# A change to a kernel

A Trainium2 kernel in raw Bass. Each change is traced through the code before it is run; then its result is given, and at the end why.

## The inputs

From the reference program:

~~~python
kernel_name = 'mk_flamingo_gated_d1_seqx_r4_0bcec6'
~~~

The reference program's inputs, by name, type and shape:

~~~text
x: float32 [2, 512, 1024]
ctx_4096: float32 [2, 1024, 1024]
g_xattn: float32 [1]
g_ffn: float32 [1]
L0_xattn_x1_scale: float32 [1]
L0_xattn_x1_zp: float32 [1]
L0_xattn_x2_scale: float32 [1]
L0_xattn_x2_zp: float32 [1]
L0_ffn_W_base: float32 [1024, 1024]
L0_ffn_b_base: float32 [1024]
L0_ffn_W_gate: float32 [8, 1024]
L0_ffn_W_thr: float32 [1024]
L0_ffn_b_thr: float32 [1]
L0_ffn_A_w: float32 [8, 16, 1024]
L0_ffn_B_w: float32 [8, 1024, 16]
~~~

## The kernel

This version passes the check below.

~~~python
from contextlib import ExitStack
import concourse.bass as bass
from concourse import mybir
F32 = mybir.dt.float32
F32R = mybir.dt.float32r
BF16 = mybir.dt.bfloat16
FP16 = mybir.dt.float16
ALU = mybir.AluOpType
ACT = mybir.ActivationFunctionType
AX = mybir.AxisListType
P = 128
ROUND = 12582912.0
QMAX = 255.0
CENTRE = 128.0
EPS = 1e-5
SCALING = 2.0
MAX_THRESHOLD = 0.125
def gated_block(nc, x, ctx_in, g_x, g_f, x1_scale, x1_zp, x2_scale, x2_zp,
                W_base, b_base, W_gate, W_thr, b_thr, A_w, B_w, out):
    B, S, D = x.shape
    O = W_base.shape[0]
    E, R, _ = A_w.shape
    assert E * R == P and O == D
    KT = D // P
    MT = S // P
    T = B * MT
    H = 512
    NH = D // H
    KH = KT // NH
    CPH = KT // 2
    CPB = NH * CPH
    G = P + E + 1
    GP = G + G % 2
    WC = GP + O
    NP = 3
    step = -(-WC // (2 * NP)) * 2
    piece = [(i * step, min((i + 1) * step, WC)) for i in range(NP)]
    outp = [(max(GP - a, 0), max(a - GP, 0), b - max(a, GP)) for a, b in piece]
    NS = 6
    NW = 3
    A1_AFTER = 3
    WH = O // P // NH
    chunks = [("ctx", c) for c in range(CPB)] + [("A", 0), ("gates", 0)]
    chunks += [("W", o) for o in range(O // P)] + [("B", 0)]
    chunks += [("ctx", c) for c in range(CPB, B * CPB)]
    slot_of = {key: n % NS for n, key in enumerate(chunks)}
    turn_of = {key: n // NS + 1 for n, key in enumerate(chunks)}
    early = [("A", 0, 0), ("A", 0, 1), ("gates", 0, 0)] + [("W", o, i) for o in range(2) for i in range(NH)]
    late = [("W", o, i) for o in range(2, O // P) for i in range(NH)] + [("B", 0, 0), ("B", 0, 1)]
    flips = [("q1", t) for t in range(MT)] + [("rows", 0), ("cols", 0, 0), ("cols", 0, 1)] + early
    flips += [("ln", 0, 0), ("ln", 0, 1)] + late[:3]
    for t in range(T):
        if t == A1_AFTER:
            flips += [("rows", 1), ("cols", 1, 0), ("cols", 1, 1)]
        if t == 0:
            flips += late[3:12]
        if t + 1 < T:
            flips += [("ln", t + 1, 0), ("ln", t + 1, 1)]
        flips += [("hw", t, 0)]
        if t == 0:
            flips += late[12:]
        if t + 2 == A1_AFTER:
            flips += [("q1", MT), ("q1", MT + 1)]
        if t + 1 == A1_AFTER:
            flips += [("q1", MT + 2), ("q1", MT + 3)]
    flip_no = {key: n for n, key in enumerate(flips)}
    flip_bank_of, before_in_bank, last_in_bank = {}, {}, {}
    n_alternate = 0
    for n, key in enumerate(flips):
        if key in early:
            i = (5, 0, 7, 6, 5, 0, 6)[early.index(key)]
        elif key in late:
            i = (5, 3, 7, 4, 5, 3, 4, 5, 3, 4, 5, 3, 4, 5)[late.index(key)]
        elif key[0] == "q1" and key[1] >= MT:
            i = (1, 2, 5, 4)[key[1] - MT]
        else:
            i = 6 + n_alternate % 2
            n_alternate += 1
        flip_bank_of[key] = i
        before_in_bank[key] = last_in_bank.get(i)
        last_in_bank[i] = key
    copies = [k for k in flips if k[0] == "q1"]
    col_sums = [k for k in flips if k[0] == "cols"]
    reads = [k for k in flips if k[0] not in ("q1", "cols")]
    split_keys = [k for k in reads if k[0] != "rows"]
    copy_no = {key: n for n, key in enumerate(copies)}
    read_no = {key: n for n, key in enumerate(reads)}
    split_no = {key: n for n, key in enumerate(split_keys)}
    col_adds = [(0, 0, 1), (0, 1, 1), (0, 0, 2), (0, 0, 3), (0, 1, 2), (0, 1, 3)]
    col_adds += [(1, 1, 0), (1, 1, 1), (1, 1, 2), (1, 0, 0), (1, 1, 3), (1, 0, 1), (1, 0, 2), (1, 0, 3)]
    own_col_adds = [(0, 0, 0), (0, 1, 0)]
    works = [("q", t) for t in range(MT)] + [("n", 0), ("n", 1), ("n", 2), ("q", MT), ("q", MT + 1), ("n", 3)]
    works += [("q", MT + 2), ("q", MT + 3)] + [("n", t) for t in range(MT, T)]
    work_no = {key: n for n, key in enumerate(works)}
    es = ExitStack()
    with es:
        def sb(name, shape, dt=F32):
            return es.enter_context(nc.sbuf_tensor(name, shape, dt))
        def sem(name):
            return es.enter_context(nc.semaphore(name))
        xs = sb("xs", [P, T, D])
        q2 = sb("q2", [P, KT, D], BF16)
        ring = sb("ring", [P, NS, 2 * H])
        work = sb("work", [P, NW, D])
        q1 = sb("q1", [P, 2, D], BF16)
        q1T = sb("q1T", [P, KT, S], BF16)
        WTh = sb("WTh", [P, KT, WC], F32R)
        WTl = sb("WTl", [P, KT, WC], F32R)
        BTh = sb("BTh", [P, O], F32R)
        BTl = sb("BTl", [P, O], F32R)
        lnTh = sb("lnTh", [P, 2, D], F32R)
        lnTl = sb("lnTl", [P, 2, D], F32R)
        hw = sb("hw", [P, P])
        hwTh = sb("hwTh", [P, P], F32R)
        hwTl = sb("hwTl", [P, P], F32R)
        colbc = sb("colbc", [P, D])
        tb = sb("tb", [P, O])
        idf = sb("idf", [P, P])
        idb = sb("idb", [P, P], BF16)
        ones_b = sb("ones_b", [P, P], BF16)
        ones_h = sb("ones_h", [P, P], FP16)
        colacc = sb("colacc", [P, NH, H], FP16)
        mhalf = sb("mhalf", [P, 1])
        prm = sb("prm", [P, 8])
        con = sb("con", [P, 16])
        st = sb("st", [P, 2, T, 2, 6])
        mv = sb("mv", [P, 2, T, 2])
        cf = sb("cf", [P, 2, T, 5])
        rt = sb("rt", [P, T])
        gt = sb("gt", [P, 2, 64])
        bank = [es.enter_context(nc.psum_tensor(f"bank{i}", [P, H], F32)) for i in range(8)]
        S1, Z1, S2, Z2, GX, GF, BT_ = [prm[:, i:i + 1] for i in range(7)]
        (R1, R2, TGX, TGF, SS, CA, D1, D1C, RROW, BROW, NBT, Z1D, D2) = [con[:, i:i + 1] for i in range(13)]
        s_scales = sem("s_scales")
        s_param = sem("s_param")
        s_recip = sem("s_recip")
        s_bias = sem("s_bias")
        x_loaded = [sem(f"x_loaded{t}") for t in range(T)]
        slot_loaded = [sem(f"slot_loaded{s}") for s in range(NS)]
        s_ident = sem("s_ident")
        pool_step = sem("pool_step")
        dve_step = sem("dve_step")
        act_step = sem("act_step")
        s_tanh = sem("s_tanh")
        s_const = sem("s_const")
        bias_scaled = sem("bias_scaled")
        moments = [sem("ln1_moments"), sem("ln2_moments")]
        coefs = [sem("ln1_coefs"), sem("ln2_coefs")]
        q1_affine = sem("q1_affine")
        q1_ready = sem("q1_ready")
        ctx_affine = sem("ctx_affine")
        q2_ready = sem("q2_ready")
        flipped = sem("flipped")
        flip_hi = sem("flip_hi")
        col_added = sem("col_added")
        flip_read = sem("flip_read")
        q1T_copied = sem("q1T_copied")
        prod_ready = sem("prod_ready")
        x1_part = sem("x1_part")
        cols_scaled = sem("cols_scaled")
        cols_added = sem("cols_added")
        row_added = sem("row_added")
        ln_ready = sem("ln_ready")
        g_ready = sem("g_ready")
        max_ready = sem("max_ready")
        exp_ready = sem("exp_ready")
        hw_ready = sem("hw_ready")
        b_regrouped = sem("b_regrouped")
        base_part = sem("base_part")
        xb_ready = sem("xb_ready")
        out_part = sem("out_part")
        gates_loaded = sem("gates_loaded")
        s_stored = sem("s_stored")
        block = es.enter_context(nc.Block())
        def source(key):
            kind, n = key
            dst = ring[:, slot_of[key], :]
            if kind == "ctx":
                b, h, k2 = n // CPB, n % CPB // CPH, n % CPH
                src = ctx_in[b, 2 * k2 * P:2 * (k2 + 1) * P, h * H:(h + 1) * H].rearrange("(k p) n -> p k n", p=P)
                return dst.rearrange("p (k n) -> p k n", k=2), src
            if kind == "A":
                return dst, A_w.rearrange("e r d -> (e r) d")
            if kind == "W":
                return dst, W_base[n * P:(n + 1) * P, :]
            if kind == "B":
                return (dst.rearrange("p (e c) -> p e c", e=E),
                        B_w.rearrange("e (p j) r -> p e (j r)", p=P))
        @block.sync
        def _(sp):
            def load_x(t):
                b, m = t // MT, t % MT
                sp.dma_start(xs[:, t, :], x[b, m * P:(m + 1) * P, :]).then_inc(x_loaded[t], 16)
            def load(n):
                key = chunks[n]
                if n >= NS:
                    old = chunks[n - NS]
                    if old[0] == "ctx":
                        sp.wait_ge(q2_ready, old[1] + 1)
                    elif old[0] == "B":
                        sp.wait_ge(b_regrouped, 1)
                    else:
                        last = (old[0], old[1], 0 if old[0] == "gates" else 1)
                        sp.wait_ge(flipped, flip_no[last] + 1)
                s = slot_of[key]
                if key[0] == "gates":
                    sp.dma_start(ring[0:E, s, :], W_gate).then_inc(slot_loaded[s], 16)
                    sp.dma_start(ring[E:E + 1, s, :], W_thr.rearrange("(a d) -> a d", a=1)).then_inc(gates_loaded, 16)
                else:
                    dst, src = source(key)
                    sp.dma_start(dst, src).then_inc(slot_loaded[s], 16)
            load_x(0)
            load_x(1)
            for i, p in enumerate((x1_scale, x2_scale)):
                sp.dma_start(prm[:, 2 * i:2 * i + 1], p.rearrange("(a d) -> a d", a=1).to_broadcast([P, 1])
                             ).then_inc(s_scales, 16)
            for t in range(2, MT):
                load_x(t)
            for i, p in enumerate((g_x, g_f, b_thr)):
                sp.dma_start(prm[:, 4 + i:5 + i], p.rearrange("(a d) -> a d", a=1).to_broadcast([P, 1])
                             ).then_inc(s_param, 16)
            n_first = len(chunks) - CPB
            for n in range(n_first):
                if n == CPB + NS:
                    for t in range(MT, T):
                        load_x(t)
                if n == CPB:
                    sp.dma_start(tb[:, :], b_base.rearrange("(a d) -> a d", a=1).to_broadcast([P, O])).then_inc(s_bias, 16)
                load(n)
            for n in range(n_first, len(chunks)):
                load(n)
            for t in range(T):
                b, m = t // MT, t % MT
                if t < T - 1:
                    sp.wait_ge(out_part, NP * (t + 1))
                    sp.dma_start(out[b, m * P:(m + 1) * P, :], xs[:, t, :]).then_inc(s_stored, 16)
                else:
                    for i, (_, c, n) in enumerate(outp):
                        sp.wait_ge(out_part, NP * t + i + 1)
                        sp.dma_start(out[b, m * P:(m + 1) * P, c:c + n], xs[:, t, c:c + n]).then_inc(s_stored, 16)
            sp.wait_ge(s_stored, 16 * (T - 1 + NP))
        def arrived(eng, key):
            eng.wait_ge(slot_loaded[slot_of[key]], 16 * turn_of[key])
        def split_views(key):
            kind, n, i = key
            src = bank[flip_bank_of[key]]
            if kind == "hw":
                return src[:, 0:P], hwTh[:, :], hwTl[:, :]
            if kind == "ln":
                j = n % 2
                cols = slice(i * H, (i + 1) * H)
                return src[:, :], lnTh[:, j, cols], lnTl[:, j, cols]
            if kind == "B":
                v = [t_[:, :].rearrange("k (p j) -> k j p", j=8)[:, 4 * i:4 * i + 4, :] for t_ in (BTh, BTl)]
                return src[:, :].rearrange("k (j p) -> k j p", j=4), v[0], v[1]
            if kind == "gates":
                s = src[:, 0:KT * 16].rearrange("p (k c) -> p k c", k=KT)[:, :, 0:E + 1]
                return s, WTh[:, :, P:G], WTl[:, :, P:G]
            c0 = 0 if kind == "A" else GP + n * P
            s = src[:, :].rearrange("p (k c) -> p k c", k=KH)
            return s, WTh[:, i * KH:(i + 1) * KH, c0:c0 + P], WTl[:, i * KH:(i + 1) * KH, c0:c0 + P]
        def prod_bank(h, m):
            return ((3, 4, 5, 0), (1, 2, 3, 4))[h][m]
        @block.gpsimd
        def _(pool):
            n_step = [0]
            def link(ins):
                n_step[0] += 1
                ins.then_inc(pool_step, 1)
                pool.wait_ge(pool_step, n_step[0])
            link(nc.gpsimd.memset(idf[:, :], 0.0))
            link(nc.gpsimd.affine_select(out=idf[:, :], in_=idf[:, :], compare_op=ALU.not_equal, fill=1.0,
                                         base=0, pattern=[[-1, P]], channel_multiplier=1))
            nc.gpsimd.tensor_copy(idb[:, :], idf[:, :]).then_inc(s_ident, 1)
            nc.gpsimd.memset(ones_b[:, :], 1.0).then_inc(s_ident, 1)
            nc.gpsimd.memset(ones_h[:, :], 1.0).then_inc(s_ident, 1)
            link(nc.gpsimd.memset(mhalf[:, :], -0.5))
            if GP > G:
                nc.gpsimd.memset(WTh[:, :, G:GP].bitcast(F32), 0.0).then_inc(s_ident, 1)
                nc.gpsimd.memset(WTl[:, :, G:GP].bitcast(F32), 0.0).then_inc(s_ident, 1)
            def ln_coefs(i, t):
                pool.wait_ge(moments[i], t + 1)
                mean, var = mv[:, i, t, 0:1], mv[:, i, t, 1:2]
                ve, y, c, scale, bias = [cf[:, i, t, n:n + 1] for n in range(5)]
                link(nc.gpsimd.tensor_scalar(ve, var, EPS, None, ALU.add))
                link(nc.gpsimd.tensor_tensor(scale if i else y, ve, mhalf[:, :], ALU.pow))
                if i == 0:
                    link(nc.gpsimd.tensor_tensor(scale, y, R1, ALU.mult))
                    link(nc.gpsimd.tensor_tensor(c, mean, scale, ALU.mult))
                    nc.gpsimd.tensor_tensor(bias, Z1, c, ALU.subtract).then_inc(coefs[i], 1)
                else:
                    link(nc.gpsimd.tensor_tensor(c, mean, scale, ALU.mult))
                    nc.gpsimd.tensor_scalar(bias, c, -1.0, None, ALU.mult).then_inc(coefs[i], 1)
            n_add = [0]
            def sum_k(c):
                b, h, k2 = c // CPB, c % CPB // CPH, c % CPH
                pool.wait_ge(q2_ready, c + 1)
                tiles = [q2[:, 2 * k2 + i, h * H:(h + 1) * H] for i in range(2)]
                if k2 == 0:
                    nc.gpsimd.tensor_tensor(colacc[:, h, :], tiles[0], tiles[1], ALU.add).then_inc(col_added, 1)
                    n_add[0] += 1
                else:
                    for tile in tiles:
                        pool.wait_ge(col_added, n_add[0])
                        nc.gpsimd.tensor_tensor(colacc[:, h, :], colacc[:, h, :], tile, ALU.add).then_inc(col_added, 1)
                        n_add[0] += 1
            def add_columns(batch):
                pool.wait_ge(q1_affine, (batch + 1) * MT)
                for b, h, m in [c for c in col_adds if c[0] == batch]:
                    pool.wait_ge(cols_scaled, col_sums.index(("cols", b, h)) + 1)
                    if h == 0:
                        pool.wait_ge(x1_part, b * NH * MT + m + 1)
                    part = xs[:, b * MT + m, h * H:(h + 1) * H]
                    nc.gpsimd.tensor_tensor(part, part, colbc[:, h * H:(h + 1) * H], ALU.add).then_inc(cols_added, 1)
                    if (b, h, m) in ((0, 0, 2), (1, 1, 3)):
                        ln_coefs(1, b * MT)
            def add_bias(t):
                pool.wait_ge(row_added, t + 1)
                nc.gpsimd.tensor_tensor(xs[:, t, :], xs[:, t, :], tb[:, :], ALU.add).then_inc(xb_ready, 1)
            pool.wait_ge(s_scales, 4 * 16)
            pool.wait_ge(s_recip, 1)
            for m in range(MT):
                ln_coefs(0, m)
            for c in range(CPH):
                sum_k(c)
            add_columns(0)
            ln_coefs(1, 1)
            ln_coefs(1, 2)
            ln_coefs(0, MT)
            ln_coefs(0, MT + 1)
            pool.wait_ge(bias_scaled, 1)
            for t in range(T):
                if t == A1_AFTER:
                    add_columns(1)
                    for m in range(MT + 1, T):
                        ln_coefs(1, m)
                add_bias(t)
                if t == 0:
                    ln_coefs(1, 3)
                    ln_coefs(0, MT + 2)
                if t + 2 == A1_AFTER:
                    ln_coefs(0, MT + 3)
                    for c in range(CPB, CPB + 2):
                        sum_k(c)
                if t + 1 == A1_AFTER:
                    for c in range(CPB + 2, 2 * CPB):
                        sum_k(c)
        @block.scalar
        def _(act):
            for i, p in enumerate((x1_zp, x2_zp)):
                act.dma_start(prm[:, 2 * i + 1:2 * i + 2], p.rearrange("(a d) -> a d", a=1).to_broadcast([P, 1])
                              ).then_inc(s_scales, 16)
            def work_free(key):
                n = work_no[key]
                if n >= NW:
                    kind, t = works[n - NW]
                    if kind == "q":
                        act.wait_ge(q1_ready, t + 1)
                    else:
                        act.wait_ge(flipped, flip_no["ln", t, 1] + 1)
                return work[:, n % NW, :]
            def affine_q1(t):
                w = work_free(("q", t))
                act.wait_ge(coefs[0], t + 1)
                nc.scalar.activation(w, xs[:, t, :], ACT.Identity, bias=cf[:, 0, t, 4:5],
                                     scale=cf[:, 0, t, 3:4]).then_inc(q1_affine, 1)
            def affine_ctx(c):
                arrived(act, ("ctx", c))
                s = ring[:, slot_of["ctx", c], :]
                nc.scalar.activation(s, s, ACT.Identity, bias=Z2, scale=R2).then_inc(ctx_affine, 1)
            def add_row_term(t):
                if t % MT == 0:
                    act.wait_ge(flip_read, read_no["rows", t // MT] + 1)
                act.wait_ge(ln_ready, t + 1)
                nc.scalar.activation(xs[:, t, :], xs[:, t, :], ACT.Identity, bias=rt[:, t:t + 1],
                                     scale=1.0).then_inc(row_added, 1)
            def copy_q1T(t):
                m = t % MT
                act.wait_ge(flipped, flip_no["q1", t] + 1)
                if t >= MT and m == 0:
                    act.wait_ge(prod_ready, NH * MT)
                nc.scalar.copy(q1T[:, :, m * P:(m + 1) * P],
                               bank[flip_bank_of["q1", t]][:, :].bitcast(BF16).rearrange("p (k c) -> p k c", k=KT)
                               ).then_inc(q1T_copied, 1)
            def scale_columns(b, h):
                act.wait_ge(flipped, flip_no["cols", b, h] + 1)
                act.wait_ge(s_const, 1)
                nc.scalar.activation(colbc[:, h * H:(h + 1) * H], bank[flip_bank_of["cols", b, h]][:, :],
                                     ACT.Identity, scale=D1C).then_inc(cols_scaled, 1)
            def split_hi(key):
                act.wait_ge(flipped, flip_no[key] + 1)
                if key[0] == "ln" and key[1] >= 2:
                    act.wait_ge(base_part, NP * (key[1] - 1))
                if key[0] == "hw" and key[1]:
                    act.wait_ge(base_part, NP * key[1])
                src, hi, _ = split_views(key)
                nc.scalar.copy(hi, src).then_inc(flip_hi, 1)
            def normalise(t):
                w = work_free(("n", t))
                act.wait_ge(coefs[1], t + 1)
                nc.scalar.activation(w, xs[:, t, :], ACT.Identity, bias=cf[:, 1, t, 4:5],
                                     scale=cf[:, 1, t, 3:4]).then_inc(ln_ready, 1)
            def gate_exps(t):
                j = t % 2
                g = bank[3 * j]
                act.wait_ge(g_ready, t + 1)
                act.wait_ge(max_ready, t + 1)
                nc.scalar.activation(gt[:, j, 2:3], g[:, G - 1:G], ACT.Exp, bias=NBT, scale=-1.0).then_inc(exp_ready, 1)
                nc.scalar.activation(gt[:, j, 8:8 + E], g[:, P:P + E], ACT.Exp, bias=gt[:, j, 1:2],
                                     accum_out=gt[:, j, 4:5]).then_inc(exp_ready, 1)
            affine_q1(0)
            affine_q1(1)
            affine_q1(2)
            act.wait_ge(s_recip, 2)
            affine_ctx(0)
            copy_q1T(0)
            affine_q1(3)
            copy_q1T(1)
            act.wait_ge(s_param, 3 * 16)
            nc.scalar.activation(TGX, GX, ACT.Tanh).then_inc(s_tanh, 1)
            nc.scalar.activation(TGF, GF, ACT.Tanh).then_inc(s_tanh, 1)
            affine_ctx(1)
            copy_q1T(2)
            copy_q1T(3)
            for c in range(2, CPB):
                affine_ctx(c)
            scale_columns(0, 0)
            scale_columns(0, 1)
            act.wait_ge(s_bias, 16)
            nc.scalar.activation(tb[:, :], tb[:, :], ACT.Identity, scale=TGF).then_inc(bias_scaled, 1)
            for key in early:
                split_hi(key)
            normalise(0)
            for key in [("ln", 0, 0), ("ln", 0, 1)] + late[:7]:
                split_hi(key)
            normalise(1)
            for key in late[7:10]:
                split_hi(key)
            for t in range(T):
                if t + 1 == MT:
                    normalise(MT)
                if t == 0:
                    arrived(act, ("B", 0))
                    act.wait_ge(cols_added, NH * MT - len(own_col_adds))
                    act.wait_ge(x1_part, NH * MT)
                    nc.scalar.copy(colbc[:, :].rearrange("p (j e r) -> p e j r", j=8, e=E),
                                   ring[:, slot_of["B", 0], :].rearrange("p (e j r) -> p e j r", e=E, j=8)
                                   ).then_inc(b_regrouped, 1)
                gate_exps(t)
                add_row_term(t)
                if t == 0:
                    for key in late[10:12]:
                        split_hi(key)
                if t + 1 < T:
                    split_hi(("ln", t + 1, 0))
                    split_hi(("ln", t + 1, 1))
                split_hi(("hw", t, 0))
                if t == 0:
                    for key in late[12:]:
                        split_hi(key)
                if t + 2 < T and t + 2 != MT:
                    normalise(t + 2)
                if t + 3 == A1_AFTER:
                    affine_q1(MT)
                    affine_q1(MT + 1)
                    affine_ctx(CPB)
                    affine_ctx(CPB + 1)
                if t + 2 == A1_AFTER:
                    affine_q1(MT + 2)
                    affine_q1(MT + 3)
                    copy_q1T(MT)
                    copy_q1T(MT + 1)
                    affine_ctx(CPB + 2)
                    affine_ctx(CPB + 3)
                if t + 1 == A1_AFTER:
                    affine_ctx(CPB + 4)
                    affine_ctx(CPB + 5)
                    copy_q1T(MT + 2)
                    copy_q1T(MT + 3)
                    affine_ctx(CPB + 6)
                    affine_ctx(CPB + 7)
                    scale_columns(1, 0)
                    scale_columns(1, 1)
        @block.vector
        def _(dve):
            n_step = [0]
            def link(ins):
                n_step[0] += 1
                ins.then_inc(dve_step, 1)
                dve.wait_ge(dve_step, n_step[0])
            def half_stats(i, t, h):
                b, m = t // MT, t % MT
                if i == 0:
                    dve.wait_ge(x_loaded[t], 16)
                else:
                    dve.wait_ge(x1_part, (b * NH + h) * MT + m + 1)
                    if (b, h, m) not in own_col_adds:
                        dve.wait_ge(cols_added, col_adds.index((b, h, m)) + 1)
                nc.vector.bn_stats(st[:, i, t, h, :], xs[:, t, h * H:(h + 1) * H]).then_inc(dve_step, 1)
                n_step[0] += 1
            def ln_moments(i, t, halves=range(NH)):
                for h in halves:
                    half_stats(i, t, h)
                dve.wait_ge(dve_step, n_step[0])
                nc.vector.bn_aggr(mv[:, i, t, :], st[:, i, t, :, :].rearrange("p a b -> p (a b)")).then_inc(moments[i], 1)
            def round_q1(t):
                dve.wait_ge(q1_affine, t + 1)
                w = work[:, work_no["q", t] % NW, :]
                q = q1[:, t % 2, :]
                if t >= 2:
                    dve.wait_ge(flipped, flip_no["q1", t - 2] + 1)
                link(nc.vector.tensor_scalar(q, w, ROUND, ROUND + CENTRE, ALU.add, ALU.subtract))
                nc.vector.tensor_scalar(q, q, QMAX - CENTRE, -CENTRE, ALU.min, ALU.max).then_inc(q1_ready, 1)
            def round_ctx(c):
                b, h, k2 = c // CPB, c % CPB // CPH, c % CPH
                dve.wait_ge(ctx_affine, c + 1)
                s = ring[:, slot_of["ctx", c], :]
                q = q2[:, 2 * k2:2 * k2 + 2, h * H:(h + 1) * H]
                if b:
                    dve.wait_ge(prod_ready, NH * MT)
                link(nc.vector.tensor_scalar(q, s.rearrange("p (k n) -> p k n", k=2),
                                             ROUND, ROUND + CENTRE, ALU.add, ALU.subtract))
                nc.vector.tensor_scalar(q, q, QMAX - CENTRE, -CENTRE, ALU.min, ALU.max).then_inc(q2_ready, 1)
            def row_term(b):
                dve.wait_ge(flipped, flip_no["rows", b] + 1)
                nc.vector.tensor_scalar(rt[:, b * MT:(b + 1) * MT], bank[flip_bank_of["rows", b]][:, 0:MT], RROW, BROW,
                                        ALU.mult, ALU.add).then_inc(flip_read, 1)
            def add_product(b, h, m):
                n = (b * NH + h) * MT + m
                dve.wait_ge(prod_ready, n + 1)
                if h and (b, h, m) not in own_col_adds:
                    dve.wait_ge(cols_added, col_adds.index((b, h, m)) + 1)
                part = xs[:, b * MT + m, h * H:(h + 1) * H]
                nc.vector.scalar_tensor_tensor(out=part, in0=bank[prod_bank(h, m)][:, :], scalar=CA, in1=part,
                                               op0=ALU.mult, op1=ALU.add).then_inc(x1_part, 1)
            def add_column(b, h, m):
                dve.wait_ge(cols_scaled, col_sums.index(("cols", b, h)) + 1)
                if h == 0:
                    dve.wait_ge(x1_part, b * NH * MT + m + 1)
                part = xs[:, b * MT + m, h * H:(h + 1) * H]
                link(nc.vector.tensor_tensor(part, part, colbc[:, h * H:(h + 1) * H], ALU.add))
            def split_lo(key):
                dve.wait_ge(flip_hi, split_no[key] + 1)
                src, hi, lo = split_views(key)
                nc.vector.tensor_tensor(lo, src, hi.bitcast(F32), ALU.subtract).then_inc(flip_read, 1)
            def gate_max(t):
                j = t % 2
                dve.wait_ge(g_ready, t + 1)
                link(nc.vector.tensor_reduce(gt[:, j, 0:1], bank[3 * j][:, P:P + E], AX.X, ALU.max))
                nc.vector.tensor_scalar(gt[:, j, 1:2], gt[:, j, 0:1], -1.0, None, ALU.mult).then_inc(max_ready, 1)
            def gate_weights(t):
                j = t % 2
                g = gt[:, j, :]
                dve.wait_ge(exp_ready, 2 * (t + 1))
                link(nc.vector.tensor_scalar(g[:, 3:4], g[:, 2:3], 1.0, 1.0 / MAX_THRESHOLD, ALU.add, ALU.mult))
                link(nc.vector.reciprocal(g[:, 5:7], g[:, 3:5]))
                link(nc.vector.tensor_scalar(g[:, 16:16 + E], g[:, 8:8 + E], g[:, 6:7], g[:, 5:6],
                                             ALU.mult, ALU.subtract))
                link(nc.vector.tensor_scalar(g[:, 24:24 + E], g[:, 16:16 + E], 0.0, 0.0, ALU.max, ALU.add,
                                             accum_out=g[:, 32:33]))
                link(nc.vector.tensor_scalar(g[:, 33:34], g[:, 32:33], 0.0, g[:, 32:33], ALU.is_equal, ALU.add))
                link(nc.vector.reciprocal(g[:, 34:35], g[:, 33:34]))
                link(nc.vector.tensor_scalar(g[:, 40:40 + E], g[:, 24:24 + E], g[:, 34:35], SCALING,
                                             ALU.mult, ALU.mult))
                if t:
                    dve.wait_ge(flipped, flip_no["hw", t - 1, 0] + 1)
                nc.vector.tensor_tensor(hw[:, :].rearrange("p (e r) -> p e r", e=E),
                                        bank[3 * j][:, 0:P].rearrange("p (e r) -> p e r", e=E),
                                        g[:, 40:40 + E].unsqueeze(2).to_broadcast([P, E, R]),
                                        ALU.mult).then_inc(hw_ready, 1)
            def finish(t):
                j = t % 2
                dve.wait_ge(xb_ready, t + 1)
                for i, (a, c, n) in enumerate(outp):
                    dve.wait_ge(base_part, NP * t + i + 1)
                    part = xs[:, t, c:c + n]
                    nc.vector.scalar_tensor_tensor(out=part, in0=bank[3 * j + i][:, a:a + n], scalar=TGF, in1=part,
                                                   op0=ALU.mult, op1=ALU.add).then_inc(out_part, 1)
            ln_moments(0, 0)
            dve.wait_ge(s_scales, 4 * 16)
            nc.vector.reciprocal(R1, S1).then_inc(s_recip, 1)
            nc.vector.reciprocal(R2, S2).then_inc(s_recip, 1)
            for t in range(1, MT):
                ln_moments(0, t)
            round_q1(0)
            round_q1(1)
            round_ctx(0)
            round_q1(2)
            round_q1(3)
            link(nc.vector.tensor_scalar(D1, Z1, -1.0, CENTRE, ALU.mult, ALU.add))
            link(nc.vector.tensor_scalar(D2, Z2, -1.0, CENTRE, ALU.mult, ALU.add))
            link(nc.vector.tensor_tensor(SS, S1, S2, ALU.mult))
            round_ctx(1)
            dve.wait_ge(s_param, 3 * 16)
            dve.wait_ge(s_tanh, 2)
            link(nc.vector.tensor_tensor(CA, SS, TGX, ALU.mult))
            nc.vector.tensor_tensor(D1C, CA, D1, ALU.mult).then_inc(s_const, 1)
            dve.wait_ge(s_const, 1)
            link(nc.vector.tensor_tensor(RROW, CA, D2, ALU.mult))
            round_ctx(2)
            link(nc.vector.tensor_tensor(Z1D, RROW, D1, ALU.mult))
            link(nc.vector.tensor_scalar(BROW, Z1D, float(D), None, ALU.mult))
            round_ctx(3)
            row_term(0)
            for c in range(4, CPB):
                round_ctx(c)
            link(nc.vector.tensor_scalar(NBT, BT_, -1.0, None, ALU.mult))
            for m in range(MT):
                add_product(0, 0, m)
            add_column(0, 0, 0)
            half_stats(1, 0, 0)
            add_column(0, 1, 0)
            add_product(0, 1, 0)
            split_lo(early[0])
            ln_moments(1, 0, (1,))
            split_lo(early[1])
            split_lo(early[2])
            split_lo(early[3])
            add_product(0, 1, 1)
            for key in early[4:]:
                split_lo(key)
            add_product(0, 1, 2)
            split_lo(("ln", 0, 0))
            split_lo(("ln", 0, 1))
            add_product(0, 1, 3)
            for key in late[:3]:
                split_lo(key)
            ln_moments(1, 1)
            for key in late[3:10]:
                split_lo(key)
            for t in range(T):
                gate_max(t)
                gate_weights(t)
                if t == 0:
                    for key in late[10:12]:
                        split_lo(key)
                if t + 1 < T:
                    split_lo(("ln", t + 1, 0))
                    split_lo(("ln", t + 1, 1))
                if t + 1 == A1_AFTER:
                    round_ctx(CPB + 2)
                split_lo(("hw", t, 0))
                if t == 0:
                    ln_moments(1, 2)
                    ln_moments(0, MT)
                    for key in late[12:]:
                        split_lo(key)
                    ln_moments(0, MT + 1)
                    ln_moments(1, 3)
                if t == A1_AFTER:
                    for m in range(1, MT):
                        ln_moments(1, MT + m)
                if t == 0:
                    ln_moments(0, MT + 2)
                if t + 2 == A1_AFTER:
                    ln_moments(0, MT + 3)
                    round_q1(MT)
                    round_q1(MT + 1)
                    round_ctx(CPB)
                    round_ctx(CPB + 1)
                if t + 1 == A1_AFTER:
                    round_ctx(CPB + 3)
                    round_q1(MT + 3)
                    round_ctx(CPB + 4)
                    round_ctx(CPB + 5)
                finish(t)
                if t + 2 == A1_AFTER:
                    round_q1(MT + 2)
                if t + 1 == A1_AFTER:
                    round_ctx(CPB + 6)
                    row_term(1)
                    round_ctx(CPB + 7)
                    add_product(1, 0, 0)
                    add_product(1, 0, 1)
                    add_product(1, 0, 2)
                    add_product(1, 0, 3)
                    add_product(1, 1, 0)
                    add_product(1, 1, 1)
                    add_product(1, 1, 2)
                    ln_moments(1, MT)
                    add_product(1, 1, 3)
        @block.tensor
        def _(pe):
            mm = nc.tensor.matmul
            def flip_bank(key):
                old = before_in_bank[key]
                if old and old in copy_no:
                    pe.wait_ge(q1T_copied, copy_no[old] + 1)
                elif old in col_sums:
                    pe.wait_ge(cols_scaled, col_sums.index(old) + 1)
                elif old:
                    pe.wait_ge(flip_read, read_no[old] + 1)
                return bank[flip_bank_of[key]]
            def flip_q1(t):
                pe.wait_ge(q1_ready, t + 1)
                pb = flip_bank(("q1", t))[:, :].bitcast(BF16)
                for k in range(KT):
                    ins = nc.tensor.transpose(pb[:, k * P:(k + 1) * P], q1[:, t % 2, k * P:(k + 1) * P], idb[:, :])
                ins.then_inc(flipped, 1)
            def row_sums(b):
                pe.wait_ge(q1T_copied, (b + 1) * MT)
                pb = flip_bank(("rows", b))
                for m in range(MT):
                    for k in range(KT):
                        ins = mm(pb[:, m:m + 1], q1T[:, k, m * P:(m + 1) * P], ones_b[:, 0:1],
                                 start=(k == 0), stop=(k == KT - 1))
                ins.then_inc(flipped, 1)
            def product_step(h, m, k):
                return mm(bank[prod_bank(h, m)][:, :], q1T[:, k, m * P:(m + 1) * P],
                          q2[:, k, h * H:(h + 1) * H], start=(k == 0), stop=(k == KT - 1))
            def first_half(b, after_chunk):
                for k2 in range(CPH):
                    pe.wait_ge(q2_ready, b * NH * CPH + k2 + 1)
                    for m in range(MT):
                        if k2 == 0:
                            pe.wait_ge(q1T_copied, b * MT + (m + 1 if b == 0 or m == 0 else MT))
                        if k2 == 0 and b and m == 3:
                            pe.wait_ge(out_part, NP * (A1_AFTER - 1) + 1)
                        for k in (2 * k2, 2 * k2 + 1):
                            ins = product_step(0, m, k)
                        if k == KT - 1:
                            ins.then_inc(prod_ready, 1)
                    if k2 in after_chunk:
                        after_chunk[k2]()
            def second_half(b, after_tile):
                for k2 in range(CPH):
                    pe.wait_ge(q2_ready, (b * NH + 1) * CPH + k2 + 1)
                    for m in range(2):
                        for k in (2 * k2, 2 * k2 + 1):
                            ins = product_step(1, m, k)
                        if k == KT - 1:
                            ins.then_inc(prod_ready, 1)
                    if k2 == 2 and 0 in after_tile:
                        after_tile[0]()
                for m in range(1, MT):
                    if m >= 2:
                        pe.wait_ge(x1_part, b * NH * MT + m - 1)
                        for k in range(KT):
                            ins = product_step(1, m, k)
                        ins.then_inc(prod_ready, 1)
                    if m in after_tile:
                        after_tile[m]()
            def column_sums(b, h):
                pb = flip_bank(("cols", b, h))
                if (b, h) == (0, 1):
                    pe.wait_ge(q2_ready, (b * NH + h + 1) * CPH)
                    for k in range(KT):
                        ins = mm(pb[:, :], ones_b[:, :], q2[:, k, h * H:(h + 1) * H], start=(k == 0), stop=(k == KT - 1))
                else:
                    pe.wait_ge(col_added, (b + h + 1) * (KT - 1))
                    ins = mm(pb[:, :], ones_h[:, :], colacc[:, h, :], start=True, stop=True)
                ins.then_inc(flipped, 1)
            def flip_weight(key):
                if key[0] == "gates":
                    flip_gates()
                elif key[0] == "B":
                    flip_B(key[2])
                else:
                    flip_weights(*key)
            def flip_weights(kind, n, i):
                pb = flip_bank((kind, n, i))
                s = ring[:, slot_of[kind, n], :]
                if i == 0:
                    arrived(pe, (kind, n))
                for k in range(KH):
                    ins = nc.tensor.transpose(pb[:, k * P:(k + 1) * P], s[:, (i * KH + k) * P:(i * KH + k + 1) * P],
                                              idf[:, :])
                ins.then_inc(flipped, 1)
            def flip_gates():
                arrived(pe, ("gates", 0))
                pe.wait_ge(gates_loaded, 16)
                pb = flip_bank(("gates", 0, 0))
                for k in range(KT):
                    ins = nc.tensor.transpose(pb[:, k * 16:k * 16 + E + 1],
                                              ring[0:E + 1, slot_of["gates", 0], k * P:(k + 1) * P],
                                              idf[0:E + 1, 0:E + 1])
                ins.then_inc(flipped, 1)
            def flip_B(i):
                pb = flip_bank(("B", 0, i))
                pe.wait_ge(b_regrouped, 1)
                for j in range(4):
                    ins = nc.tensor.transpose(pb[:, j * P:(j + 1) * P], colbc[:, (4 * i + j) * P:(4 * i + j + 1) * P],
                                              idf[:, :])
                ins.then_inc(flipped, 1)
            def flip_ln(t):
                pe.wait_ge(ln_ready, t + 1)
                s = work[:, work_no["n", t] % NW, :]
                for i in range(NH):
                    pb = flip_bank(("ln", t, i))
                    for k in range(KH):
                        ins = nc.tensor.transpose(pb[:, k * P:(k + 1) * P],
                                                  s[:, (i * KH + k) * P:(i * KH + k + 1) * P], idf[:, :])
                    ins.then_inc(flipped, 1)
            def combined(t, i, weights=()):
                j = t % 2
                a, b = piece[i]
                o = bank[3 * j + i][:, 0:b - a]
                weights = list(weights)
                for k in range(KT):
                    hi, lo = lnTh[:, j, k * P:(k + 1) * P], lnTl[:, j, k * P:(k + 1) * P]
                    mm(o, hi, WTh[:, k, a:b], start=(k == 0), stop=False, skip_group_check=True)
                    mm(o, hi, WTl[:, k, a:b], start=False, stop=False, skip_group_check=True)
                    ins = mm(o, lo, WTh[:, k, a:b], start=False, stop=(k == KT - 1), skip_group_check=True)
                    if weights and k == 1:
                        pe.wait_ge(x1_part, NH * MT)
                    if weights and k:
                        flip_weight(weights.pop(0))
                if i == 0:
                    ins.then_inc(g_ready, 1)
            def flip_hw(t):
                pe.wait_ge(hw_ready, t + 1)
                pb = flip_bank(("hw", t, 0))
                nc.tensor.transpose(pb[:, 0:P], hw[:, :], idf[:, :]).then_inc(flipped, 1)
            def moe(t):
                j = t % 2
                pe.wait_ge(flip_read, read_no[late[-1] if t == 0 else ("hw", t, 0)] + 1)
                hi, lo = hwTh[:, :], hwTl[:, :]
                for i, (a, c, n) in enumerate(outp):
                    o = bank[3 * j + i][:, a:a + n]
                    mm(o, hi, BTh[:, c:c + n], start=False, stop=False, skip_group_check=True)
                    mm(o, hi, BTl[:, c:c + n], start=False, stop=False, skip_group_check=True)
                    mm(o, lo, BTh[:, c:c + n], start=False, stop=True, skip_group_check=True).then_inc(base_part, 1)
            def keep_busy(n):
                for _ in range(n):
                    mm(bank[1][:, 0:P], idb[:, :], idb[:, :], start=True, stop=True)
            def flip_early(a, b):
                pe.wait_ge(x1_part, MT)
                for key in early[a:b]:
                    flip_weight(key)
            pe.wait_ge(s_ident, 3 + 2 * (GP > G))
            pe.wait_ge(coefs[0], 1)
            keep_busy(32)
            for t in range(MT):
                flip_q1(t)
                keep_busy(6)
            first_half(0, {0: lambda: row_sums(0)})
            second_half(0, {0: lambda: (column_sums(0, 0), column_sums(0, 1)),
                            1: lambda: flip_early(0, 4),
                            2: lambda: flip_early(4, 7)})
            flip_ln(0)
            flip_weight(late[0])
            pe.wait_ge(x1_part, NH * MT - 1)
            flip_weight(late[1])
            flip_weight(late[2])
            pe.wait_ge(flip_read, read_no[early[5]] + 1)
            for t in range(T):
                if t == A1_AFTER:
                    first_half(1, {0: lambda: (row_sums(1), column_sums(1, 0))})
                    pe.wait_ge(out_part, NP * t)
                    column_sums(1, 1)
                    second_half(1, {})
                    pe.wait_ge(x1_part, 2 * NH * MT - 1)
                if t >= 2:
                    pe.wait_ge(out_part, NP * (t - 1))
                if t == 1:
                    pe.wait_ge(flip_read, read_no[late[-1]] + 1)
                pe.wait_ge(flip_read, read_no["ln", t, 1] + 1)
                combined(t, 0, late[3:10] if t == 0 else ())
                if t == 0:
                    for key in late[10:12]:
                        flip_weight(key)
                if t + 1 < T:
                    flip_ln(t + 1)
                if t == 0:
                    pe.wait_ge(flip_read, read_no[late[5]] + 1)
                if t == A1_AFTER:
                    pe.wait_ge(x1_part, 2 * NH * MT)
                if t + 1 == A1_AFTER:
                    pe.wait_ge(q1T_copied, MT + 2)
                combined(t, 1)
                flip_hw(t)
                if t == 0:
                    pe.wait_ge(flip_read, read_no[late[11]] + 1)
                combined(t, 2, late[12:] if t == 0 else ())
                if t + 2 == A1_AFTER or t + 1 == A1_AFTER:
                    pe.wait_ge(out_part, NP * t)
                    first = 2 * MT - 2 * (A1_AFTER - t)
                    flip_q1(first)
                    flip_q1(first + 1)
                moe(t)
_INS = ['x', 'ctx_4096', 'g_xattn', 'g_ffn', 'L0_xattn_x1_scale', 'L0_xattn_x1_zp', 'L0_xattn_x2_scale',
        'L0_xattn_x2_zp', 'L0_ffn_W_base', 'L0_ffn_b_base', 'L0_ffn_W_gate', 'L0_ffn_W_thr', 'L0_ffn_b_thr',
        'L0_ffn_A_w', 'L0_ffn_B_w']
def kernel(**inputs):
    import numpy as _np
    import concourse.bacc as _bacc
    from concourse import mybir as _mybir
    from concourse.bass_utils import run_bass_kernel_spmd as _run
    nc = _bacc.Bacc("TRN2", target_bir_lowering=False, num_devices=1)
    arrays, args = {}, []
    for name in _INS:
        a = _np.ascontiguousarray(inputs[name])
        arrays[f"in_{name}_dram"] = a
        args.append(nc.dram_tensor(f"in_{name}_dram", a.shape, _mybir.dt.from_np(a.dtype), kind="ExternalInput").ap())
    shape = inputs['x'].shape
    args.append(nc.dram_tensor("out_0_dram", shape, _mybir.dt.float32, kind="ExternalOutput").ap())
    gated_block(nc, *args)
    r = _run(nc, [arrays], core_ids=[0])
    return r.results[0]["out_0_dram"]
~~~

## The check

Each version is built for the chip and then run in the instruction-level simulator with its race detector on. The run must end, and the outputs must be finite and agree with the reference within bounds. A version can fail by a data race, a semaphore race, a deadlock, NaN or inf, wrong values, a read of memory that it has not written, or a refusal by the build. The simulator fills memory that was never written with NaN and refuses most reads of bytes that still belong to an earlier tile.

## Change 1, to the kernel above

~~~diff
--- before.py
+++ after.py
@@ -5,12 +5,11 @@
 F32R = mybir.dt.float32r
 BF16 = mybir.dt.bfloat16
 FP16 = mybir.dt.float16
+U8 = mybir.dt.uint8
 ALU = mybir.AluOpType
 ACT = mybir.ActivationFunctionType
 AX = mybir.AxisListType
 P = 128
-ROUND = 12582912.0
-QMAX = 255.0
 CENTRE = 128.0
 EPS = 1e-5
 SCALING = 2.0
@@ -37,7 +36,8 @@
     piece = [(i * step, min((i + 1) * step, WC)) for i in range(NP)]
     outp = [(max(GP - a, 0), max(a - GP, 0), b - max(a, GP)) for a, b in piece]
     NS = 6
-    NW = 3
+    NW = 2
+    NU = 3
     A1_AFTER = 3
     WH = O // P // NH
     chunks = [("ctx", c) for c in range(CPB)] + [("A", 0), ("gates", 0)]
@@ -89,9 +89,6 @@
     col_adds = [(0, 0, 1), (0, 1, 1), (0, 0, 2), (0, 0, 3), (0, 1, 2), (0, 1, 3)]
     col_adds += [(1, 1, 0), (1, 1, 1), (1, 1, 2), (1, 0, 0), (1, 1, 3), (1, 0, 1), (1, 0, 2), (1, 0, 3)]
     own_col_adds = [(0, 0, 0), (0, 1, 0)]
-    works = [("q", t) for t in range(MT)] + [("n", 0), ("n", 1), ("n", 2), ("q", MT), ("q", MT + 1), ("n", 3)]
-    works += [("q", MT + 2), ("q", MT + 3)] + [("n", t) for t in range(MT, T)]
-    work_no = {key: n for n, key in enumerate(works)}
     es = ExitStack()
     with es:
         def sb(name, shape, dt=F32):
@@ -102,6 +99,8 @@
         q2 = sb("q2", [P, KT, D], BF16)
         ring = sb("ring", [P, NS, 2 * H])
         work = sb("work", [P, NW, D])
+        q1u = sb("q1u", [P, 2, D], U8)
+        q2u = sb("q2u", [P, NU, 2 * H], U8)
         q1 = sb("q1", [P, 2, D], BF16)
         q1T = sb("q1T", [P, KT, S], BF16)
         WTh = sb("WTh", [P, KT, WC], F32R)
@@ -123,7 +122,7 @@
         mhalf = sb("mhalf", [P, 1])
         prm = sb("prm", [P, 8])
         con = sb("con", [P, 16])
-        st = sb("st", [P, 2, T, 2, 6])
+        st = sb("st", [P, T, 2, 6])
         mv = sb("mv", [P, 2, T, 2])
         cf = sb("cf", [P, 2, T, 5])
         rt = sb("rt", [P, T])
@@ -196,7 +195,7 @@
                 if n >= NS:
                     old = chunks[n - NS]
                     if old[0] == "ctx":
-                        sp.wait_ge(q2_ready, old[1] + 1)
+                        sp.wait_ge(ctx_affine, old[1] + 1)
                     elif old[0] == "B":
                         sp.wait_ge(b_regrouped, 1)
                     else:
@@ -350,24 +349,18 @@
             for i, p in enumerate((x1_zp, x2_zp)):
                 act.dma_start(prm[:, 2 * i + 1:2 * i + 2], p.rearrange("(a d) -> a d", a=1).to_broadcast([P, 1])
                               ).then_inc(s_scales, 16)
-            def work_free(key):
-                n = work_no[key]
-                if n >= NW:
-                    kind, t = works[n - NW]
-                    if kind == "q":
-                        act.wait_ge(q1_ready, t + 1)
-                    else:
-                        act.wait_ge(flipped, flip_no["ln", t, 1] + 1)
-                return work[:, n % NW, :]
             def affine_q1(t):
-                w = work_free(("q", t))
+                if t >= 2:
+                    act.wait_ge(q1_ready, t - 1)
                 act.wait_ge(coefs[0], t + 1)
-                nc.scalar.activation(w, xs[:, t, :], ACT.Identity, bias=cf[:, 0, t, 4:5],
+                nc.scalar.activation(q1u[:, t % 2, :], xs[:, t, :], ACT.Identity, bias=cf[:, 0, t, 4:5],
                                      scale=cf[:, 0, t, 3:4]).then_inc(q1_affine, 1)
             def affine_ctx(c):
                 arrived(act, ("ctx", c))
                 s = ring[:, slot_of["ctx", c], :]
-                nc.scalar.activation(s, s, ACT.Identity, bias=Z2, scale=R2).then_inc(ctx_affine, 1)
+                if c >= NU:
+                    act.wait_ge(q2_ready, c - NU + 1)
+                nc.scalar.activation(q2u[:, c % NU, :], s, ACT.Identity, bias=Z2, scale=R2).then_inc(ctx_affine, 1)
             def add_row_term(t):
                 if t % MT == 0:
                     act.wait_ge(flip_read, read_no["rows", t // MT] + 1)
@@ -396,7 +389,9 @@
                 src, hi, _ = split_views(key)
                 nc.scalar.copy(hi, src).then_inc(flip_hi, 1)
             def normalise(t):
-                w = work_free(("n", t))
+                if t >= NW:
+                    act.wait_ge(flipped, flip_no["ln", t - NW, 1] + 1)
+                w = work[:, t % NW, :]
                 act.wait_ge(coefs[1], t + 1)
                 nc.scalar.activation(w, xs[:, t, :], ACT.Identity, bias=cf[:, 1, t, 4:5],
                                      scale=cf[:, 1, t, 3:4]).then_inc(ln_ready, 1)
@@ -496,31 +491,26 @@
                     dve.wait_ge(x1_part, (b * NH + h) * MT + m + 1)
                     if (b, h, m) not in own_col_adds:
                         dve.wait_ge(cols_added, col_adds.index((b, h, m)) + 1)
-                nc.vector.bn_stats(st[:, i, t, h, :], xs[:, t, h * H:(h + 1) * H]).then_inc(dve_step, 1)
+                nc.vector.bn_stats(st[:, t, h, :], xs[:, t, h * H:(h + 1) * H]).then_inc(dve_step, 1)
                 n_step[0] += 1
             def ln_moments(i, t, halves=range(NH)):
                 for h in halves:
                     half_stats(i, t, h)
                 dve.wait_ge(dve_step, n_step[0])
-                nc.vector.bn_aggr(mv[:, i, t, :], st[:, i, t, :, :].rearrange("p a b -> p (a b)")).then_inc(moments[i], 1)
+                nc.vector.bn_aggr(mv[:, i, t, :], st[:, t, :, :].rearrange("p a b -> p (a b)")).then_inc(moments[i], 1)
             def round_q1(t):
                 dve.wait_ge(q1_affine, t + 1)
-                w = work[:, work_no["q", t] % NW, :]
-                q = q1[:, t % 2, :]
                 if t >= 2:
                     dve.wait_ge(flipped, flip_no["q1", t - 2] + 1)
-                link(nc.vector.tensor_scalar(q, w, ROUND, ROUND + CENTRE, ALU.add, ALU.subtract))
-                nc.vector.tensor_scalar(q, q, QMAX - CENTRE, -CENTRE, ALU.min, ALU.max).then_inc(q1_ready, 1)
+                nc.vector.tensor_scalar(q1[:, t % 2, :], q1u[:, t % 2, :], -CENTRE, None, ALU.add).then_inc(q1_ready, 1)
             def round_ctx(c):
                 b, h, k2 = c // CPB, c % CPB // CPH, c % CPH
                 dve.wait_ge(ctx_affine, c + 1)
-                s = ring[:, slot_of["ctx", c], :]
                 q = q2[:, 2 * k2:2 * k2 + 2, h * H:(h + 1) * H]
                 if b:
                     dve.wait_ge(prod_ready, NH * MT)
-                link(nc.vector.tensor_scalar(q, s.rearrange("p (k n) -> p k n", k=2),
-                                             ROUND, ROUND + CENTRE, ALU.add, ALU.subtract))
-                nc.vector.tensor_scalar(q, q, QMAX - CENTRE, -CENTRE, ALU.min, ALU.max).then_inc(q2_ready, 1)
+                nc.vector.tensor_scalar(q, q2u[:, c % NU, :].rearrange("p (k n) -> p k n", k=2),
+                                        -CENTRE, None, ALU.add).then_inc(q2_ready, 1)
             def row_term(b):
                 dve.wait_ge(flipped, flip_no["rows", b] + 1)
                 nc.vector.tensor_scalar(rt[:, b * MT:(b + 1) * MT], bank[flip_bank_of["rows", b]][:, 0:MT], RROW, BROW,
@@ -784,7 +774,7 @@
                 ins.then_inc(flipped, 1)
             def flip_ln(t):
                 pe.wait_ge(ln_ready, t + 1)
-                s = work[:, work_no["n", t] % NW, :]
+                s = work[:, t % NW, :]
                 for i in range(NH):
                     pb = flip_bank(("ln", t, i))
                     for k in range(KH):
~~~

### Trace

1. The diff, hunk by hunk.
   - Constants: `U8` is added; `ROUND` and `QMAX` go.
   - `NW` goes from 3 to 2, and `NU = 3` is new.
   - `works` and `work_no` go.
   - Buffers: `q1u` [P,2,D] and `q2u` [P,3,2H] in uint8 are new; `st` loses its LN axis.
   - SP `load`: a slot that held ctx is released on `ctx_affine`, not `q2_ready`.
   - ACT: `affine_q1` writes `q1u[t%2]`, `affine_ctx` writes `q2u[c%3]`, and `normalise` writes `work[t%2]`, each with a new reuse wait.
   - DVE: `half_stats` and `ln_moments` index `st[:, t]`; `round_q1` and `round_ctx` become one `tensor_scalar` each, and their `link` calls go.
   - PE: `flip_ln` reads `work[:, t % NW, :]`.

2. Space. The layout fixes D=1024, H=512, KT=8, MT=4, B=2, T=8, CPH=4, CPB=8. The columns `gt[8:8+E]` and `gt[16:16+E]` imply E≤8; E=8 gives GP=138 and WC=1162.
   - Bytes per partition: xs 32768, q2 16384, ring 24576, work 8192, q1u 2048, q2u 3072, q1 4096, q1T 8192.
   - WTh+WTl 74368, BTh+BTl 8192, lnTh+lnTl 16384, hw trio 1536, colbc+tb 8192.
   - idf, idb and the two ones tiles 1280, colacc 2048.
   - Small ones: mhalf 4, prm 32, con 64, st 384, mv 128, cf 320, rt 32, gt 512, together 1476.
   - The sum is 212804. The Trainium skill's SBUF page gives 224 KiB less a 16 KiB descriptor scratch, which is 212992. Rounding `mhalf` up to 32 bytes gives 212832, still 160 below. It fits, narrowly; with the old `st` it would have been 213188 and would not.

3. `st` sharing. Can `bn_stats` of LN2 overwrite `st[:, t]` while `bn_aggr` of LN1 still reads it? DVE issue order alone is not taken as the answer.
   - `bn_aggr(0,t)` does `.then_inc(moments[0], 1)`; Pool `ln_coefs(0,t)` waits `moments[0] >= t+1` and ends with `coefs[0]`; ACT `affine_q1(t)` waits that and increments `q1_affine`; DVE `round_q1(t)` waits `q1_affine >= t+1`.
   - Tiles 0..3: all four `round_q1` precede `half_stats(1, 0, 0)`.
   - Tiles 4..7: `round_q1(7)` comes in trip 2, before `ln_moments(1, MT)` later in that trip; 5..7 follow in trip 3.
   - Tile 0's split pair writes half 0 early and half 1 later, with nothing between touching `st[:,0]`. Completion of the aggregate's read is carried by the semaphores, so this closes.

4. Removed links. `n_step` counts only incrementing calls, so removing both the call and its increment keeps values equal. Does a neighbour lean on a removed wait?
   - D1, D2, SS, CA, RROW, Z1D, BROW and NBT each use `link`; D1C is followed by `dve.wait_ge(s_const, 1)`.
   - `bn_aggr` waits `dve_step >= n_step[0]` itself.
   - The new rounding op reads an ACT-written buffer after `q1_affine` or `ctx_affine`, and its output is read by others after `q1_ready` or `q2_ready`. No DVE consumer was covered only by the removed links.

5. `q1u`, two slots. `affine_q1(2)` waits `q1_ready >= 1`, so `round_q1(0)` has read slot 0. `affine_q1(3)` waits 2; `affine_q1(4)` waits 3; `affine_q1(7)` waits 6, which is `round_q1(5)`. Reads wait `q1_affine >= t+1`. Each slot is written before it is read.

6. `q2u`, three slots. `affine_ctx(3)` waits `q2_ready >= 1`, c=8 waits 6, and c=15 waits 13, meaning `round_ctx(12)`. Slot c%3 was last read by `round_ctx(c-3)`, whose increment is number c-2. That matches.

7. Deadlock: ACT now depends on DVE progress at each chunk.
   - Batch 0: c=4 needs `round_ctx(1)`, whose input is ACT's earlier `affine_ctx(1)`. c=5 needs `round_ctx(2)`, behind `s_tanh`, which ACT has already issued. c=7 needs `round_ctx(4)`, behind `row_term(0)`; that needs PE `row_sums(0)`, issued after k2=0, needing `q2_ready >= 1` and four q1T copies, all earlier on ACT.
   - Trip 1: `affine_q1(6)` and `(7)` need `round_q1(4)` and `(5)`. DVE reaches those after `split_lo(("hw",1,0))` and `ln_moments(0,7)`, which need no later ACT work, and their own inputs come from ACT trip 0. `affine_ctx(11)` needs `round_ctx(8)`, before `finish(1)`.
   - Trip 2: `affine_ctx(13)` needs `round_ctx(10)`, placed before `split_lo(("hw",2,0))`. `copy_q1T(6)` and `(7)` need PE flips behind `q1_ready` 7 and 8 and `out_part >= 6`. `round_q1(7)` follows `round_ctx(11)` and has input from ACT trip 1. `affine_ctx(14)` and `(15)` need `round_ctx(11)` and `(12)`, both before `finish(2)`; (12) uses `affine_ctx(12)`, already issued.
   - No cycle appears.

8. Ring release. Does any reader of a ctx slot remain after `ctx_affine`? `round_ctx` now reads `q2u`, and ACT no longer writes the ring there. Chunk 6 (ctx 6) reuses slot 0 after `ctx_affine >= 1`, when that activation has completed. Since that activation followed `arrived`, the slot's earlier 16 increments had landed before the next DMA. `ctx_affine` has increments only from ACT, so SP's wait has one meaning.

9. `work`, two slots. `normalise(0)` and `(1)` write fresh slots. `normalise(2)` waits `flip_no["ln",0,1]+1`; PE issues `flip_ln(0)` before its loop. `normalise(4)`, at the top of trip 3, needs ln 2, flipped in PE trip 1. `normalise(7)`, in trip 5, needs ln 5, and ACT has by then waited for ln 6. `flip_ln(t)` reads the same `t % NW` after `ln_ready >= t+1`. The q tiles left this buffer, so the old mixed numbering has no remaining user.

10. Operands. An ACT write of uint8 into SBUF is not a PSUM narrow write. DVE reads uint8 and writes bf16 in SBUF; its compute is fp32, and integers -128..127 are exact in bf16. The `(k n)` view of 1024 bytes matches the [P,2,512] output.

11. Values. The old code rounded to nearest even and clamped to 0..255 before subtracting 128. The new code leaves both to the float-to-uint8 output conversion in the activation. If that rounds to nearest and saturates, the result is identical. If it truncates or wraps, results drift by about half a quantum or worse. The Trainium skill does not say which conversion applies, so no printed line establishes a fault here.

12. Weighing. Ordering, slot reuse, counts and space all close. The riskiest new access is the LN2 `bn_stats` into the shared `st`, closed by `dve.wait_ge(q1_affine, t + 1)` in `round_q1`. The remaining doubt is the uint8 conversion, with the 160-byte space margin behind it. The forecast is a pass, with wrong values as the main alternative.

Verdict before the run: it passes the check (chance of passing: 80 in 100).

### Result

The version passed the check. It also gave the right result on a Trainium2 chip.

## Why change 1 passed

A near version was refused by the build:

~~~text
AssertionError: ran out of SBUF while allocating tensor gt (dt.float32[128, 2, 64]); need 512B, have 128B (base=229216, top=229344)
  line 887, in kernel: gated_block(nc, *args)
  line 129, in gated_block: gt = sb("gt", [P, 2, 64])
  line 95, in sb: return es.enter_context(nc.sbuf_tensor(name, shape, dt))
~~~

From that version to this one:

~~~diff
--- before.py
+++ after.py
@@ -123,5 +123,5 @@
         prm = sb("prm", [P, 8])
         con = sb("con", [P, 16])
-        st = sb("st", [P, 2, T, 2, 6])
+        st = sb("st", [P, T, 2, 6])
         mv = sb("mv", [P, 2, T, 2])
         cf = sb("cf", [P, 2, T, 5])
@@ -492,5 +492,5 @@
                     if (b, h, m) not in own_col_adds:
                         dve.wait_ge(cols_added, col_adds.index((b, h, m)) + 1)
-                nc.vector.bn_stats(st[:, i, t, h, :], xs[:, t, h * H:(h + 1) * H]).then_inc(dve_step, 1)
+                nc.vector.bn_stats(st[:, t, h, :], xs[:, t, h * H:(h + 1) * H]).then_inc(dve_step, 1)
                 n_step[0] += 1
             def ln_moments(i, t, halves=range(NH)):
@@ -498,5 +498,5 @@
                     half_stats(i, t, h)
                 dve.wait_ge(dve_step, n_step[0])
-                nc.vector.bn_aggr(mv[:, i, t, :], st[:, i, t, :, :].rearrange("p a b -> p (a b)")).then_inc(moments[i], 1)
+                nc.vector.bn_aggr(mv[:, i, t, :], st[:, t, :, :].rearrange("p a b -> p (a b)")).then_inc(moments[i], 1)
             def round_q1(t):
                 dve.wait_ge(q1_affine, t + 1)
~~~

The change adds `q1u` and `q2u` (2048 + 3072 bytes per partition) and takes 4096 from `work`, so SBUF is nearly full. The near version's message says `gt` needed 512 bytes and 128 were left between base=229216 and top=229344.

The only allocation that differs is `st`: `[P, 2, T, 2, 6]` is 768 bytes, `[P, T, 2, 6]` is 384. The 384 saved and the 128 left make exactly 512, so `gt` fits with 0 bytes spare. The deciding rule, that an allocation may not pass `top`, comes from the message.

The saving makes both LayerNorms of a tile share `st[:, t]`. The second `bn_stats` must not overwrite what the first `bn_aggr` still reads. The code keeps this: `bn_aggr` increments `moments[0]`, Pool's `ln_coefs(0, t)` leads to `coefs[0]`, ACT's `affine_q1(t)` to `q1_affine`, and DVE's `dve.wait_ge(q1_affine, t + 1)` in `round_q1(t)` comes before that tile's second statistics: tiles 0 to 3 before `half_stats(1, 0, 0)`, tile 7's in trip 2, before `ln_moments(1, MT)`. A version without that wait was not run.

Rounding now rests on the uint8 output conversion; the run and the chip agree with the reference within the check.

The trace in hindsight. The forecast was right. Steps 2 and 3 decided it: the smaller `st` makes the kernel fit, and the `q1_affine` chain makes sharing it safe.

Step 2 is false in "still 160 below", as is step 12's "160-byte space margin": by the message 128 + 384 - 512 leaves 0. Its finding that the old `st` would not fit is confirmed.

Step 11 is false in "clamped to 0..255 before subtracting 128": the old code subtracts `ROUND + CENTRE` first, then clamps to -128..127.

Step 2's sum rests on E=8. Step 11 left the uint8 conversion open; the result settles it for these inputs, in simulator and on chip.

To carry over. When a change adds buffers to an almost full SBUF and pays by letting two uses share one, add up the bytes up to the last allocation, and trace a semaphore chain from the first use's last read to the second use's first write for every tile.
